# A change to a kernel

A Trainium2 kernel in raw Bass. Each change is traced through the code before it is run; then its result is given, and at the end why.

## The inputs

The reference program's inputs, by name, type and shape:

~~~text
x: float32 [8, 128, 256]
ctx_2048: float32 [8, 128, 256]
mask_BxS2_bk0: bool [8, 128]
L0_attn_W_attn: float32 [256, 768]
L0_attn_W_proj: float32 [256, 256]
L0_attn_lambda_q1: float32 [256]
L0_attn_lambda_k1: float32 [256]
L0_attn_lambda_q2: float32 [256]
L0_attn_lambda_k2: float32 [256]
L0_xattn_W_fc: float32 [256, 256]
L0_xattn_b_fc: float32 [256]
L0_xattn_W_q: float32 [256, 256]
L0_xattn_b_q: float32 [256]
L0_xattn_W_k: float32 [256, 256]
L0_xattn_b_k: float32 [256]
L0_xattn_W_v: float32 [256, 256, 1, 1]
L0_xattn_b_v: float32 [256]
L0_ffn_ln1_w: float32 [256]
L0_ffn_ln2_w: float32 [256]
L0_ffn_kv_d_w: float32 [256, 64]
L0_ffn_q_d_w: float32 [256, 64]
L0_ffn_k_u_w: float32 [64, 128]
L0_ffn_v_u_w: float32 [64, 256]
L0_ffn_q_u_w: float32 [64, 128]
L0_ffn_rope_k_w: float32 [256, 128]
L0_ffn_rope_q_w: float32 [64, 128]
L0_ffn_o_w: float32 [256, 256]
L0_ffn_sh_gate: float32 [256, 128]
L0_ffn_sh_up: float32 [256, 128]
L0_ffn_sh_down: float32 [128, 256]
L0_ffn_r_gate: float32 [7, 256, 128]
L0_ffn_r_up: float32 [7, 256, 128]
L0_ffn_r_down: float32 [7, 128, 256]
L0_ffn_router_w: float32 [256, 7]
L0_ffn_router_b: float32 [7]
L1_attn_Wq: float32 [256, 256]
L1_attn_Wk: float32 [256, 256]
L1_attn_Wv: float32 [256, 256]
L1_attn_Wo: float32 [256, 256]
L1_attn_gamma: float32 [16]
L1_attn_beta: float32 [16]
L1_ffn_router_w: float32 [64, 256]
L1_ffn_gate_up_proj: float32 [64, 128, 256]
L1_ffn_down_proj: float32 [64, 256, 64]
L1_ffn_shared_gate_w: float32 [64, 256]
L1_ffn_shared_up_w: float32 [64, 256]
L1_ffn_shared_down_w: float32 [256, 64]
L1_ffn_shared_expert_gate_w: float32 [1, 256]
~~~

## The kernel

This version passes the check below. Parts that the changes do not touch are left out, as marked.

~~~python
from contextlib import ExitStack
import numpy as np
import concourse.bass as bass
from concourse import mybir
F32 = mybir.dt.float32
BF16 = mybir.dt.bfloat16
F32R = mybir.dt.float32r
I32 = mybir.dt.int32
U8 = mybir.dt.uint8
ALU = mybir.AluOpType
ACT = mybir.ActivationFunctionType
AX_X = mybir.AxisListType.X
P = 128
NB = 8
D = 256
KC = D // P
GROUPS = 2
GB = NB // GROUPS
NH = 16
HD = D // NH
EPS = 1e-5
NEG = -1e30
LAT = 64
# ... lines 24 to 28 left out
C_ID, C_TRI, C_NEG, C_COS, C_SIN, C_MASK, C_SEL, C_PAR, C_ONE = 0, 128, 256, 384, 512, 640, 644, 646, 648
C_END = 650
WEIGHTS = {
# ... lines 32 to 38 left out
ROWS = {"bv": D, "rb": E0, "gb": 2 * HD}
class Phase:
    total = {}
    def __init__(self, name, fires, turns=NB):
        self.name, self.fires = name, fires
        self.base = dict(Phase.total)
        for s, n in fires.items():
            Phase.total[s] = Phase.total.get(s, 0) + n * turns
def build(nc, t_in, out):
    Phase.total = {}
    common = {"xt_ps": 1, "xt_sb": 1}
    attn = dict(common, v_ps=1, va_sb=1, mv_sb=1, s_ps=2, o_ps=1, ou_sb=1, on_ps=1, rec=1, o_sb=1, z_sb=1)
    norm = dict(bst=1, bag=1, bve=1, bpw=1, x_out=1)
    soft = dict(attn, mx=2, mt_ps=1, mt_sb=1, st_ps=1, exp=2)
# ... lines 53 to 64 stand in the diff
    ROUTE1 = Phase("route1", dict(rt_ps=2, rt_sb=2, ht_m=1, ht_h=1, ht=1, lg_ps=1, lg_sb=1), turns=GROUPS)
    RULE1 = Phase("rule1", dict(lg_e=1, r1=4, r2=1, r3=1, r4=1, r5=1, r6=1, r7=1, cb=1, cbt_ps=1, cbt_sb=1), turns=GROUPS)
    MOE1 = Phase("moe1", dict(bst=8, bag=8, bve=2, bpw=2, x_out=8), turns=1)
    ctx = ExitStack()
    with ctx:
        def sb(name, shape, dt=F32):
            return ctx.enter_context(nc.sbuf_tensor(name, shape, dt))
        def sem(name):
            return ctx.enter_context(nc.semaphore(name))
        X = sb("X", [P, NB, D])
# ... lines 75 to 80 left out
        W = {n: sb(n, [P, c]) for n, c in WEIGHTS.items()}
        R = {n: sb("row_" + n, [P, c]) for n, c in ROWS.items()}
        CONST = sb("CONST", [P, C_END])
# ... lines 84 to 88 left out
        identb = sb("identb", [P, P], BF16)
        negb = sb("negb", [P, P], BF16)
        negbT = sb("negbT", [P, P], BF16)
        neghalf = sb("neghalf", [P, 32])
        lam = sb("lam", [P, 8])
        ones = sb("ones", [P, P])
        lamp = sb("lamp", [P, 2, KC])
        qscale = sb("qscale", [P, 1])
        junk = sb("junk", [P, D])
        xcur = sb("xcur", [P, D])
        junk_a = sb("junk_a", [P, D])
        xT = sb("xT", [P, KC, P])
        rtT = sb("rtT", [P, KC, P])
        rT = sb("rT", [P, 2 * KC, P])
        latT = sb("latT", [P, P])
        stat = sb("stat", [P, 2, KC, P])
        raw = sb("raw", [P, KC, P])
        rope1 = sb("rope1", [P, 2 * KC, P])
        rope2 = sb("rope2", [P, 2 * KC, P])
# ... lines 108 to 115 left out
        rec = sb("rec", [P, NH])
# ... lines 117 to 131 left out
        fm1 = sb("fm1", [P, 2 * NH, HD])
        fm2 = sb("fm2", [P, 2 * NH, HD])
        fms = sb("fms", [P, 4, 2 * NH])
# ... lines 135 to 157 left out
        blkl = [sb(f"blkl{k}", [P, BLK], F32R) for k in range(2)]
        S = ctx.enter_context(nc.psum_tensor("S", [P, 2048], F32))
        T = [ctx.enter_context(nc.psum_tensor(f"T{k}", [P, 512], F32)) for k in range(2)]
        M = ctx.enter_context(nc.psum_tensor("M", [P, 512], F32))
# ... lines 162 to 167 stand in the diff
        sems = {n: sem("s_" + n) for n in names}
        s_x0, s_x1, s_ctxt, s_ctx, s_cst, s_row = sem("s_x0"), sem("s_x1"), sem("s_ctxt"), sem("s_ctx"), sem("s_cst"), sem("s_row")
        s_w = {n: sem("s_w_" + n) for n in ("a", "b", "c", "d", "e")}
# ... lines 171 to 176 stand in the diff
        s_wb = [sem("s_wb0"), sem("s_wb1")]
        s_bm, s_bh, s_bl = sem("s_bm"), sem("s_bh"), sem("s_bl")
        s_hm, s_hh, s_hl = sem("s_hm"), sem("s_hh"), sem("s_hl")
        s_gu, s_sil, s_h0, s_hid, s_dn = sem("s_gu"), sem("s_sil"), sem("s_h0"), sem("s_hid"), sem("s_dn")
        WGROUP = {"w0_v": "a", "w0_o": "a", "wx_fc": "b", "wx_q": "b", "wx_k": "b", "wx_v": "b",
                  "cols": "b", "wm_lat": "c", "wm_kx": "c", "wm_kr": "c", "wm_up": "c", "wm_qr": "c", "wm_o": "c",
                  "w_rt0": "d", "w1_qk": "e", "w1_v": "e", "w1_o": "e", "w_rt1": "e"}
        NW = {g: 16 * sum(1 for v in WGROUP.values() if v == g) for g in "abcde"}
        def wait(eng, ph, s, i, k=0, past=False):
            per = ph.fires.get(s, 0)
            if per == 0 and (k or not (isinstance(i, int) or past)):
                return
            if per == 0:
                i = 0
            v = ph.base.get(s, 0) + per * i + k
            if isinstance(v, int) and v <= 0:
                return
            eng.wait_ge(sems[s], v)
# ... lines 195 to 199 left out
        def router(old):
            if old and old[0] is MLA0:
                return (ROUTE0, old[1])
# ... lines 203 to 210 left out
        READ_BANKS = ((M[:, :], OB[:, :]), (T[1][:, :], sbank(3)))
        RT_BANKS = ((T[0][:, :], sbank(0)), (sbank(2), sbank(3)))
        LG_BANKS = (M, T[0])
        def wv(n, k=KC):
            return W[n][:, :].rearrange("p (k n) -> p k n", k=k)
# ... lines 216 to 219 left out
        t0 = T[0][:, :].rearrange("p (k t) -> p k t", t=P)
        t1 = T[1][:, :].rearrange("p (k t) -> p k t", t=P)
# ... lines 222 to 306 left out
        def blocks(eng, m, split, unit, early=False, low=None):
# ... lines 308 to 321 left out
            for n in range(2 * ((n_blocks - 2) // 2) + 1, n_blocks):
                nxt = (n + 1, (n + 1) % 2, (n + 1) // 2 + 1) if n + 1 < n_blocks else None
                block(n, u0 + 2 * n, n % 2, n // 2 + 1, nxt)
        def walk(turn, eng, start=None, rule=None, experts=None, last=None, early=None, readout=None):
            for name, chain in (("moe0", [ATTN0, XATTN0, MLA0]), ("moe1", [ATTN1])):
# ... lines 327 to 336 stand in the diff
                elif start is not None:
                    start(m)
                if rule is not None:
# ... lines 340 to 345 left out
        def _(pool):
# ... lines 347 to 360 left out
            def a0(ph, i):
                if "rms_p" in ph.fires:
                    power(ph, i, "rms_e", "rms_p", rms[:, 2:3], rms[:, 1:2])
            def low(ph, i):
                wait(pool, ph, "ht_m", i, 1)
                dst = HTl[:, :, i, :] if isinstance(i, int) else HTl[:, :, bass.ds(i, 1), :]
# ... lines 367 to 375 left out
            def d2(ph, i):
                if "bve" in ph.fires:
                    power(ph, i, "bve", "bpw", rstd[:, :], bve[:, :])
                if ph is MLA0:
# ... lines 380 to 382 left out
                    pool.tensor_tensor(H[:, i, :], z[:, :], hrm[:, 2:3].to_broadcast([P, D]), ALU.mult).then_inc(sems["hn"], 1)
            def last(ph):
                for h in range(2):
# ... lines 386 to 398 stand in the diff
                for g in range(GROUPS):
                    power(XATTN1, g, "bve", "bpw", rstd8[:, group(g)], bve8[:, group(g)], GB)
            walk(turn, pool, last=last, readout=readout)
        @block.scalar
        def _(act):
            def load_table(func, k):
                act.activation(loaded[:, k:k + 1], neghalf[:, 0:1], func, scale=-1.0)
# ... lines 406 to 411 stand in the diff
                apart(act, "act")
                act.activation(junk_a[:, :], X[:, i, :], ACT.Square, accum_out=rms[:, 0:1]).then_inc(sems["xc0"], 1)
            def scaled(ph, i):
                wait(act, ph, "rms_p", i, 1)
                wait(act, ph, "xt_ps", i)
                apart(act, "act")
                act.activation(xcur[:, :], X[:, i, :], ACT.Copy, scale=rms[:, 2:3]).then_inc(sems["xcur"], 1)
            def x_t(ph, i):
                if i == 0 and ph is XATTN0:
                    act.wait_ge(s_w["b"], NW["b"])
                wait(act, ph, "xt_ps", i, 1)
                src = M[:, 0:D].rearrange("p (k t) -> p k t", k=KC)
                if ph.name in XT_SCALE:
                    for k in range(KC):
                        ins = act.activation(xT[:, k, :], src[:, k, :], ACT.Copy, scale=col(XT_SCALE[ph.name] + k))
                    ins.then_inc(sems["xt_sb"], 1)
                else:
                    act.activation(xT[:, :, :], src, ACT.Copy).then_inc(sems["xt_sb"], 1)
            def head_pairs(i, src):
                for r_ in range(2):
                    ins = act.activation(mv[:, i % 2, :, r_, :], src, ACT.Copy,
                                         scale=CONST[:, C_MASK + r_:C_MASK + r_ + 1])
                ins.then_inc(sems["mv_sb"], 1)
            def head_pairs_and_one(i, src):
                for r_ in range(2):
                    ins = act.activation(mv[:, i % 2, :, r_, :], src, ACT.Identity,
                                         bias=CONST[:, C_ONE + r_:C_ONE + r_ + 1],
                                         scale=CONST[:, C_MASK + r_:C_MASK + r_ + 1])
                ins.then_inc(sems["mv_sb"], 1)
            def k_pairs(ph, i):
                if ph is ATTN0:
                    wait(act, ph, "k_ps", i, 1)
                    wait(act, ph, "st_ps", i - 1)
                    head_pairs_and_one(i, t0[:, KC:2 * KC, :])
                if ph is MLA0:
                    wait(act, ph, "k_sb", i, 1)
                    wait(act, ph, "st_ps", i - 1)
                    head_pairs_and_one(i, raw[:, :, :])
                if ph is XATTN0:
                    wait(act, ph, "k_ps", i, 1)
                    wait(act, ph, "st_ps", i - 1)
                    for c_ in range(KC):
                        for r_ in range(2):
# ... lines 455 to 468 stand in the diff
                for k in range(KC):
                    ins = act.activation(rT[:, KC + k, :], t1[:, KC + k, :], ACT.Relu, bias=col(FB + k))
                ins.then_inc(sems["rc_sb"], 1)
# ... lines 472 to 480 left out
                act.activation(latT[:, :], M[:, 256:256 + P], ACT.Copy).then_inc(sems["lat_sb"], 1)
# ... lines 482 to 491 left out
                act.activation(stat[:, i % 2, :, :], t1[:, KC:2 * KC, :], ACT.Copy).then_inc(sems["qk_a"], 1)
            def weigh(ph, i, h):
                hs = slice(8 * h, 8 * h + 8)
                if ph is ATTN1:
                    wait(act, ph, "sub", i, h + 1)
                    wait(act, ph, "o_ps", i)
                    act.activation(PT[:, hs, :], SM[:, hs, :], ACT.Square, scale=0.25).then_inc(sems["exp"], 1)
                else:
                    wait(act, ph, "st_ps", i, 1)
                    wait(act, ph, "o_ps", i)
                    act.activation(PT[:, hs, :], S[:, 1024 * h:1024 * h + 1024].rearrange("p (h t) -> p h t", h=8), ACT.Exp,
                                   scale=1.0 if ph is ATTN0 else 0.25).then_inc(sems["exp"], 1)
# ... lines 504 to 507 left out
            def map_square(ph, i):
                wait(act, ph, "fm_c", i, 1)
                act.activation(fm2[:, :, :], fm1[:, :, :], ACT.Square).then_inc(sems["fm_q"], 1)
            def map_root(ph, i):
                wait(act, ph, "fm_e", i, 1)
                act.activation(fms[:, 3, :], fms[:, 2, :], ACT.Sqrt).then_inc(sems["fm_p"], 1)
            def o_t(ph, i):
                wait(act, ph, "ot_ps", i, 1)
                act.activation(OT[:, :, :], OB[:, 0:D], ACT.Copy).then_inc(sems["ot_sb"], 1)
# ... lines 517 to 549 left out
            def experts(m, name):
                def hidden_high(half, u):
# ... lines 552 to 554 left out
                    act.activation(hidh[half][:, :], hidm[half][:, :], ACT.Copy).then_inc(s_hh, 1)
# ... lines 556 to 558 left out
                        act.wait_ge(s_hid, u - 1)
                    act.activation(sil[half][:, :], T[half][:, :], ACT.Silu).then_inc(s_sil, 1)
                    hidden_high(half, u)
# ... lines 562 to 621 stand in the diff
                               ACT.Copy).then_inc(sems[sb_], 1)
            def first_group():
                for h in range(2):
                    pair_tokens(XATTN1, "xt_ps", "xt_sb", X_BANKS, 0, h)
                load_table(ACT.Exp, 2)
# ... lines 627 to 662 left out
        def _(dve):
# ... lines 664 to 682 left out
            def a0(ph, i):
                if "rms_e" in ph.fires:
                    wait(dve, ph, "xc0", i, 1)
                    wait(dve, ph, "rms_p", i)
                    dve.tensor_scalar(rms[:, 1:2], rms[:, 0:1], 1.0 / D, EPS, ALU.mult, ALU.add).then_inc(sems["rms_e"], 1)
            def reference_features(ph, i):
                wait(dve, ph, "rn_ps", i, 1)
                wait(dve, ph, "st_ps", i - 1)
                dve.tensor_tensor(stat[:, i % 2, :, :], t1[:, KC:2 * KC, :],
                                  W["cols"][:, QB:QB + KC].unsqueeze(2).to_broadcast([P, KC, P]), ALU.add).then_inc(sems["qk_a"], 1)
# ... lines 693 to 708 stand in the diff
                wait(dve, ph, "ht", i)
                dve.tensor_scalar(xm[:, :, :].bitcast(I32), rtT[:, :, :].bitcast(I32), HIGH, None,
                                  ALU.bitwise_and).then_inc(sems["ht_m"], 1)
            def logits(ph, i):
                if i == 0:
                    dve.wait_ge(s_row, 16 * len(ROWS))
                wait(dve, ph, "lg_ps", i, 1)
                dve.tensor_tensor(lg0[:, i, :], T[1][:, 256:256 + E0], R["rb"][:, :], ALU.add).then_inc(sems["lg_sb"], 1)
            def feature_map(ph, i, part):
# ... lines 718 to 739 stand in the diff
                    wait(dve, ph, "fm_v", i, 1)
                    dve.tensor_scalar(fms[:, 2, :], fms[:, 1, :], 1.0 / HD, EPS, ALU.mult, ALU.add).then_inc(sems["fm_e"], 1)
                if part == 2:
                    wait(dve, ph, "fm_p", i, 1)
# ... lines 744 to 749 stand in the diff
            def rule0(ph):
                dve.wait_ge(s_pinit, N_INIT)
                wait(dve, ph, "lg_e", 0, 1)
                dve.tensor_scalar(es[:, :, 0:7], ex[:, :, 0:7], 1.0, None, ALU.add).then_inc(sems["r1"], 1)
# ... lines 754 to 803 left out
            def maxima(ph, i):
                if ph is ATTN0 and i == 0:
                    dve.wait_ge(s_pinit, N_INIT)
                for h in range(2):
                    wait(dve, ph, "s_ps", i, h + 1)
                    wait(dve, ph, "mt_ps", i)
                    dve.tensor_reduce(mxp[:, :, 2 * h:2 * h + 2, :].rearrange("p c g (r z) -> p g c r z", z=HD)[:, :, :, :, 0],
                                      S[:, 1024 * h:1024 * h + 1024].rearrange("p (g c r t) -> p g c r t", g=2, c=KC, r=2),
                                      AX_X, ALU.max).then_inc(sems["mx"], 1)
            def maxima_t(ph, i):
                wait(dve, ph, "mt_ps", i, 1)
                wait(dve, ph, "st_ps", i)
                for r_ in range(2):
                    ins = dve.scalar_tensor_tensor(moved[:, :, r_, :], in0=S[:, 0:KC * P].rearrange("p (c t) -> p c t", c=KC),
# ... lines 818 to 823 stand in the diff
                den = ob[:, :, HD:HD + 1]
                if ph is ATTN1:
                    dve.tensor_scalar(mx[:, :], den, EPS, None, ALU.add).then_inc(sems["ze"], 1)
                    wait(dve, ph, "ze", i, 1)
                    den = mx[:, :]
                dve.reciprocal(rec[:, :], den).then_inc(sems["rec"], 1)
                wait(dve, ph, "rec", i, 1)
                wait(dve, ph, "z_sb", i)
                dve.tensor_tensor(O[:, :].rearrange("p (h d) -> p h d", h=NH), ob[:, :, 0:HD],
                                  rec[:, :].unsqueeze(2).to_broadcast([P, NH, HD]), ALU.mult).then_inc(sems["o_sb"], 1)
            def o_t(ph, i):
                wait(dve, ph, "ot_ps", i, 1)
                dve.tensor_copy(OT[:, :, :], OB[:, 0:D].rearrange("p (k t) -> p k t", k=KC)).then_inc(sems["ot_sb"], 1)
# ... lines 837 to 844 left out
            def x_out(ph, i):
                wait(dve, ph, "bpw", i, 1)
                dve.tensor_scalar(X[:, i, :], z[:, :], bag[:, 0:1], rstd[:, 0:1], ALU.subtract, ALU.mult).then_inc(sems["x_out"], 1)
# ... lines 848 to 896 left out
                        dve.tensor_scalar(hid0[half][:, :], ub[half][:, :], m["scale"], None, ALU.mult).then_inc(s_h0, 1)
# ... lines 898 to 901 left out
                        dve.scalar_tensor_tensor(hid0[half][:, :], in0=ub[half][:, :], scalar=m["scale"],
                                                 in1=wb[slot][:, 512 * half:512 * half + 512],
                                                 op0=ALU.mult, op1=ALU.mult).then_inc(s_h0, 1)
# ... lines 905 to 920 left out
            def last(ph):
# ... lines 922 to 926 left out
                                          ALU.subtract, ALU.mult).then_inc(sems["x_out"], 1)
                for h in range(2):
# ... lines 929 to 935 left out
                    dve.tensor_scalar(bve8[:, 4 * h:4 * h + 4], bag8[:, 4 * h:4 * h + 4, 1], EPS, None, ALU.add).then_inc(sems["bve"], 1)
# ... lines 937 to 939 left out
                if ph is MOE0:
                    dve.wait_ge(s_mk, 16)
                    dve.tensor_copy(MK[:, :, :].rearrange("p b t -> p (b t)"), MKU[:, :].bitcast(U8)).then_inc(s_init, 1)
# ... lines 943 to 985 stand in the diff
                                  ALU.max).then_inc(sems["mxr"], 1)
                wait(dve, XATTN1, "mxr", g, 1)
                dve.tensor_scalar(mx8[:, 1, group(g)], mx8[:, 0, group(g)], -1.0 / 16, None, ALU.mult).then_inc(sems["mx"], 1)
            def read_and_add(g):
                wait(dve, XATTN1, "exp", g, 1)
                dve.reciprocal(rc8[:, 1, group(g)], rc8[:, 0, group(g)]).then_inc(sems["rec"], 1)
                wait(dve, XATTN1, "rec", g, 1)
                dve.tensor_tensor(rc8[:, 2, group(g)], rc8[:, 1, group(g)], VALID[:, group(g)], ALU.mult).then_inc(sems["rv"], 1)
                wait(dve, XATTN1, "rv", g, 1)
                for b_ in range(GB):
                    wait(dve, XATTN1, "pr_ps", g, b_ // 2 + 1)
                    n, bank = GB * g + b_, READ_BANKS[g][b_ // 2]
# ... lines 998 to 1011 left out
                                      ALU.subtract, ALU.mult).then_inc(sems["x_out"], 1)
# ... lines 1013 to 1044 left out
        def _(pe):
            pe.wait_ge(s_cst, 16)
            def mm(out_, lhsT, rhs, start=True, stop=True, **kw):
                return pe.matmul(out_, lhsT, rhs, start=start, stop=stop, **kw)
            def over_k(out_, lhsT, rhs):
                for k in range(KC):
                    ins = mm(out_, lhsT(k), rhs(k), start=(k == 0), stop=(k == KC - 1))
                return ins
            def a0(ph, i):
                if ph is ATTN0:
                    pe.wait_ge(s_x0, 16)
                    if i >= 2:
                        pe.wait_ge(s_x1, 16)
                if ph is XATTN0:
                    wait(pe, ATTN0, "x_out", i, 1)
                if ph is MLA0:
                    wait(pe, ph, "xcur", i, 1)
                if ph is ATTN1:
                    wait(pe, MOE0, "x_out", 0, i + 1)
                wait(pe, ph, "va_sb", i)
                wait(pe, ph, "xt_sb", i)
                src = xcur if ph is MLA0 else X[:, i, :]
                for k in range(KC):
                    ins = pe.transpose(M[:, k * P:k * P + P], src[:, k * P:k * P + P], ident)
                ins.then_inc(sems["xt_ps"], 1)
            def free0(ph, i):
                wait(pe, ph, "mv_sb", i)
                wait(pe, ph, "qk_a", i)
                wait(pe, ph, "rope_a", i)
            def columns(bank, c0, w, src):
                for c_ in range(KC):
                    ins = over_k(bank[:, c0 + c_, :], lambda k: w[:, k, c_ * P:c_ * P + P], src)
                return ins
# ... lines 1078 to 1086 left out
                    columns(t0, KC, w[:, :, 256:512], lambda k: xT[:, k, :]).then_inc(sems["k_ps"], 1)
# ... lines 1088 to 1098 left out
                    over_k(M[:, 256:256 + P], lambda k: lt[:, k, :], lambda k: xT[:, k, :]).then_inc(sems["lat_ps"], 1)
            def f2(ph, i):
                if ph is ATTN0:
                    if i == 0:
                        pe.wait_ge(s_w["a"], NW["a"])
                    v = wv("w0_v")
                    over_k(M[:, 256:512], lambda k: xT[:, k, :], lambda k: v[:, k, :]).then_inc(sems["v_ps"], 1)
                if ph is XATTN0:
                    wait(pe, ph, "rc_sb", i, 1)
                    free0(ph, i)
                    columns(t0, KC, wv("wx_k"), lambda k: rT[:, KC + k, :]).then_inc(sems["k_ps"], 1)
# ... lines 1110 to 1132 stand in the diff
                        pe.wait_ge(s_wq, 16)
                    wait(pe, ph, "mv_sb", i, 1)
                    w = wv("w0_qk")
                    columns(t0, 0, w[:, :, 0:256], lambda k: xT[:, k, :]).then_inc(sems["q_ps"], 1)
                    return
                if ph is XATTN0:
                    wait(pe, ph, "rf_sb", i, 1)
                    columns(t1, KC, wv("wx_q"), lambda k: rT[:, k, :]).then_inc(sems["q_ps"], 1)
                    for k in range(KC):
                        ins = pe.transpose(t1[:, k, :], rT[:, k, :], ident)
# ... lines 1143 to 1161 stand in the diff
                y = fm1[:, :, :].rearrange("p h d -> p (h d)")
                for c_ in range(4):
                    ins = pe.transpose(T[1][:, c_ * P:c_ * P + P], y[:, c_ * P:c_ * P + P], ident)
                ins.then_inc(sems["yt_ps"], 1)
            def scores_of(ph, i):
                wait(pe, ph, "mv_sb", i, 1)
                wait(pe, ph, "q_sb" if ph is MLA0 else "qk_a", i, 1)
# ... lines 1169 to 1177 left out
                for c_ in range(KC):
                    for g, rows in enumerate(QUADS):
                        ins = mm(S[:, 512 * g + 256 * c_:512 * g + 256 * c_ + 256], stat[rows, i % 2, c_, :], mv[rows, i % 2, c_, :, :],
                                 start=ph is not MLA0, stop=ph is not MLA0 or c_ == KC - 1)
                        if c_ == KC - 1 and g % 2:
                            ins.then_inc(sems["s_ps"], 1)
            def maxima_t(ph, i):
                wait(pe, ph, "mx", i, 2)
# ... lines 1186 to 1197 stand in the diff
                            n0 = 512 * g + 256 * c_ + P * r_
                            ins = mm(S[:, n0:n0 + P], mv[rows, i % 2, c_, r_, :], moved[rows, c_, r_, :],
                                     start=ph is not MLA0, stop=ph is not MLA0 or (r_ == 1 and c_ == KC - 1))
                ins.then_inc(sems["st_ps"], 1)
# ... lines 1202 to 1214 left out
            def o_t(ph, i):
                if "ot_ps" not in ph.fires:
                    return
                wait(pe, ph, "o_sb", i, 1)
                for k in range(KC):
                    ins = pe.transpose(OB[:, k * P:k * P + P], O[:, k * P:k * P + P], ident)
                ins.then_inc(sems["ot_ps"], 1)
# ... lines 1222 to 1227 left out
            def rule(ph):
                cbs = cbs0 if ph is RULE0 else cbs1
                wait(pe, ph, "z_sb", 0, past=True)
                for i in range(NB):
# ... lines 1232 to 1235 left out
                    bank = (OB, T[1])[i // 4]
# ... lines 1237 to 1313 left out
            def router_xt(ph, i, after):
# ... lines 1315 to 1317 left out
                else:
                    wait(pe, MLA0, "rope_b", NB)
                wait(pe, ph, "lg_sb", i)
                for k in range(KC):
                    ins = pe.transpose(t1[:, k, :], H[:, i, k * P:k * P + P], ident)
                ins.then_inc(sems["rt_ps"], 1)
            def logits(ph, i):
                if i == 0:
                    pe.wait_ge(s_w["d"], NW["d"])
# ... lines 1327 to 1371 stand in the diff
                if after:
# ... lines 1373 to 1379 stand in the diff
                if rt and not now:
                    for j in ((0, 1) if before else (2,)):
                        residual(rt[0], j)
            def tokensT(g, banks, done):
                for h in range(2):
                    wait(pe, *done, GB * g + 2 * h + 2)
                    bank = banks[g][h].rearrange("p (k b t) -> p k b t", k=KC, b=2)
                    for b_ in range(2):
                        for k in range(KC):
# ... lines 1389 to 1395 stand in the diff
            def scores(g):
                wait(pe, XATTN1, "xt_sb", g, 2)
                wait(pe, ATTN1, "sub", NB)
                pe.wait_ge(s_mk2, 1)
                mm(sbank(g), identb[:, :], MKN[:, group(g), :], stop=False)
# ... lines 1401 to 1483 left out
        src = plain if plain is not None else roped
# ... lines 1485 to 1491 left out
    up = np.zeros((P, 3, D), np.float32)
# ... lines 1493 to 1546 left out
~~~

## The check

Each version is built for the chip and then run in the instruction-level simulator with its race detector on. The run must end, and the outputs must be finite and agree with the reference within bounds. A version can fail by a data race, a semaphore race, a deadlock, NaN or inf, wrong values, a read of memory that it has not written, or a refusal by the build. The simulator fills memory that was never written with NaN and refuses most reads of bytes that still belong to an earlier tile. The race detector takes semaphore waits and drains, with what follows from them, as order. Queue order serves between TensorE's matmuls and transposes, except in the row-tile case below; on another engine it does not order a compute instruction's write after an earlier compute instruction's read, whatever the distance. It also counts as data races, when nothing orders them, two engines on one PSUM bank and 32-partition quadrant, reads included; two matmuls from different row tiles of one tiling mode into one bank and quadrant; and two Pool instructions in which different Q7 cores both read or both write the same 16 partitions, the cores being counted from each operand's start partition. A wait on an engine's compute instruction covers its earlier compute instructions. Most reads of SBUF or PSUM bytes last written under another tensor's name are refused, padding included.

## Change 1, to the kernel above

~~~diff
--- before.py
+++ after.py
@@ -53,12 +53,12 @@
     proj = dict(ot_ps=1, ot_sb=1, pr_ps=1)
     ATTN0 = Phase("attn0", dict(soft, **norm, k_ps=1, q_ps=1, qk_a=1, **proj))
     XATTN0 = Phase("xattn0", dict(soft, **norm, fc_ps=1, rc_sb=1, rf_ps=1, rf_sb=1, k_ps=1, q_ps=1, rn_ps=1, qk_a=1, xbv=1, x_ref=1))
-    MLA0 = Phase("mla0", dict(soft, rms_e=1, rms_p=1, xc0=1, xcur=1, lat_ps=1, lat_sb=1, rot_ps=1, qk_ps=1, rope_a=1, rope_b=1,
+    MLA0 = Phase("mla0", dict(soft, rms_e=1, rms_p=1, xc0=1, xcur=1, lat_ps=1, lat_sb=1, k_ps=1, q_ps=1, rope_a=1, rope_b=1,
                               k_sb=1, q_sb=1, hsq=1, hms=1, hpw=1, hn=1, xh=1, **proj))
     ROUTE0 = Phase("route0", dict(rt_ps=1, rt_sb=1, ht_m=1, ht_h=1, ht=1, lg_ps=1, lg_sb=1))
     RULE0 = Phase("rule0", dict(lg_e=1, r1=1, r2=1, r3=8, r4=1, r5=1, r6=1, cb=1, cbt_ps=2, cbt_sb=2), turns=1)
     MOE0 = Phase("moe0", dict(bst=8, bag=8, bve=2, bpw=2, x_out=8), turns=1)
-    ATTN1 = Phase("attn1", dict(attn, **norm, fm_g=1, fm_b=1, fm_s=1, fm_c=1, fm_q=1, fm_v=1, fm_e=1, fm_p=1, fm_r=1, fm_y=1, yt_ps=1,
+    ATTN1 = Phase("attn1", dict(attn, **norm, fm_c=1, fm_q=1, fm_v=1, fm_e=1, fm_p=1, fm_r=1, fm_y=1, yt_ps=1,
                                 qk_ps=1, qk_a=1, sub=2, exp=2, ze=1, **proj))
     XATTN1 = Phase("xattn1", dict(xt_ps=2, xt_sb=2, s_ps=1, mxr=1, mx=1, exp=1, pt_ps=1, pt_a=1, pr_ps=2, rec=1, rv=1,
                                   z_sb=4, bst=4, bag=4, bve=1, bpw=1, x_out=4), turns=GROUPS)
@@ -162,6 +162,7 @@
         OB = ctx.enter_context(nc.psum_tensor("OB", [P, 512], F32))
         N_INIT = 20
         QUADS = [slice(32 * g, 32 * g + 32) for g in range(4)]
+        LO, HI = slice(0, LAT), slice(LAT, P)
         ident = CONST[:, C_ID:C_ID + P]
         tri = CONST[:, C_TRI:C_TRI + P]
         names = sorted(Phase.total)
@@ -171,6 +172,7 @@
         s_wlam, s_wk, s_wq = sem("s_wlam"), sem("s_wk"), sem("s_wq")
         s_negt = sem("s_negt")
         s_mk, s_mk2 = sem("s_mk"), sem("s_mk2")
+        s_beta, s_gain, s_sum, s_fold = sem("s_beta"), sem("s_gain"), sem("s_sum"), sem("s_fold")
         s_init, s_pinit, s_lam, s_lame, s_lamp = sem("s_init"), sem("s_pinit"), sem("s_lam"), sem("s_lame"), sem("s_lamp")
         s_cbd, s_out = [sem("s_cbd0"), sem("s_cbd1")], sem("s_out")
         s_blk = [sem("s_blk0"), sem("s_blk1")]
@@ -327,10 +329,10 @@
                 seq = [(ph, i) for ph in chain for i in range(NB)]
                 def batch(n):
                     return seq[n] if 0 <= n < len(seq) else None
-                for n in range(-1, len(seq) + 2):
+                for n in range(-2, len(seq) + 2):
                     if n == len(seq) and name == "moe1" and early is not None:
                         early()
-                    turn(batch(n), batch(n - 1), batch(n + 1), batch(n - 2))
+                    turn(batch(n), batch(n - 1), batch(n + 1), batch(n - 2), batch(n + 2), batch(n - 3))
                 m = MOES[name]
                 if name == "moe1" and readout is not None:
                     readout()
@@ -386,13 +388,13 @@
                     wait(pool, ph, "bve", 0, h + 1)
                     pool.tensor_tensor(rstd8[:, 4 * h:4 * h + 4], bve8[:, 4 * h:4 * h + 4], neghalf[:, 0:4],
                                        ALU.pow).then_inc(sems["bpw"], 1)
-            def turn(now, before, after, old):
-                if after and after[0] is MLA0:
-                    a0(*after)
+            def turn(now, before, after, old, far, older):
                 if after and after[0] is XATTN0:
                     plus_bias(*after)
                 if router(old):
                     low(*router(old))
+                if far and far[0] is MLA0:
+                    a0(*far)
                 if before:
                     d2(*before)
             def readout():
@@ -406,6 +408,8 @@
             act.wait_ge(s_pinit, 1)
             load_table(ACT.Exp, 0)
             act.wait_ge(s_cst, 16)
+            act.wait_ge(s_lam, 4)
+            act.activation(lam[:, 2:4], lam[:, 0:2], ACT.Exp).then_inc(s_lame, 1)
             def square(ph, i):
                 wait(act, XATTN0, "x_out", i, 1)
                 wait(act, ph, "rms_e", i)
@@ -455,14 +459,6 @@
                             ins = act.activation(mv[:, i % 2, c_, r_, :], t0[:, KC + c_, :], ACT.Identity,
                                                  bias=col(KBM + 2 * c_ + r_), scale=CONST[:, C_MASK + r_:C_MASK + r_ + 1])
                     ins.then_inc(sems["mv_sb"], 1)
-            def q_stat(ph, i):
-                wait(act, ph, "q_ps", i, 1)
-                wait(act, ph, "st_ps", i - 1)
-                if i == 0:
-                    act.wait_ge(s_lam, 4)
-                    act.activation(lam[:, 2:4], lam[:, 0:2], ACT.Exp).then_inc(s_lame, 1)
-                    act.wait_ge(s_lam, 6)
-                act.activation(stat[:, i % 2, :, :], t0[:, 0:KC, :], ACT.Copy, scale=qscale[:, 0:1]).then_inc(sems["qk_a"], 1)
             def context_features(ph, i):
                 wait(act, ph, "fc_ps", i, 1)
                 wait(act, ph, "v_ps", i)
@@ -562,60 +558,55 @@
                 blocks(act, m, splitter(m), unit)
                 if name == "moe0":
                     load_table(ACT.Sqrt, 1)
-            def maps(now, before, after):
-                if after:
-                    x_t(*after)
+            def maps(now, before, after, far):
+                if before:
+                    weigh(*before, 1)
                 if now:
                     y(*now)
-                if before:
-                    weigh(*before, 1)
                 if before and not now:
                     first_group()
+                if after:
+                    map_square(*after)
                 if before:
                     outputs(*before)
                 if after:
+                    map_root(*after)
                     values(*after)
-                    map_square(*after)
                 if before:
                     o_t(*before)
+                if far:
+                    x_t(*far)
                 if now:
                     weigh(*now, 0)
-                if after:
-                    map_root(*after)
-            def turn(now, before, after, old):
-                if ATTN1 in [t_[0] for t_ in (now, before, after) if t_]:
-                    maps(now, before, after)
+            def turn(now, before, after, old, far, older):
+                if ATTN1 in [t_[0] for t_ in (now, before, after, far) if t_]:
+                    maps(now, before, after, far)
                     return
-                nxt = after[0] if after else None
-                if nxt is MLA0:
-                    square(*after)
+                nxt, ahead = after[0] if after else None, far and far[0] is MLA0
                 if now:
                     values(*now)
-                if nxt is MLA0:
-                    scaled(*after)
-                if nxt in (ATTN0, XATTN0):
+                if after:
                     x_t(*after)
                 if before:
                     outputs(*before)
                 if nxt is MLA0:
-                    x_t(*after)
                     latent(*after)
                 if nxt is XATTN0:
                     context_features(*after)
+                if ahead:
+                    square(*far)
                 if after:
                     k_pairs(*after)
                 if nxt is XATTN0:
                     token_features(*after)
                 if now:
                     weigh(*now, 0)
+                    weigh(*now, 1)
                 if router(old):
                     router_xt(*router(old))
-                if now:
-                    weigh(*now, 1)
-                if router(old):
                     high(*router(old))
-                if nxt is ATTN0:
-                    q_stat(*after)
+                if ahead:
+                    scaled(*far)
             def pair_tokens(ph, ps, sb_, banks, g, h):
                 wait(act, ph, ps, g, h + 1)
                 act.activation(tokT[:, :, pair(g, h), :], banks[g][h].rearrange("p (k b t) -> p k b t", k=KC, b=2),
@@ -693,16 +684,19 @@
                 wait(dve, ph, "xbv", i, 1)
                 dve.tensor_tensor(X[:, i, :], T[1][:, 0:D], X[:, i, :], ALU.add).then_inc(sems["x_ref"], 1)
             def rope(ph, i):
-                for s, tb, cc, dst in ((1, t1, C_SIN, rope2), (0, t0, C_COS, rope1)):
-                    wait(dve, ph, "qk_ps" if s == 0 else "rot_ps", i, 1)
-                    dve.tensor_tensor(dst[:, :, :], tb, CONST[:, cc:cc + P].unsqueeze(1).to_broadcast([P, 2 * KC, P]),
-                                      ALU.mult).then_inc(sems["rope_a" if s == 0 else "rope_b"], 1)
+                both = CONST[:, C_COS:C_COS + 2 * P].rearrange("p (w t) -> p w t", w=2).unsqueeze(2).to_broadcast([P, 2, KC, P])
+                def rotated(bank, dst, s_in, s_out_):
+                    wait(dve, ph, s_in, i, 1)
+                    dve.tensor_tensor(dst[:, :, :].rearrange("p (w c) t -> p w c t", w=2),
+                                      bank.rearrange("p (w c) t -> p w c t", w=2), both, ALU.mult).then_inc(sems[s_out_], 1)
+                rotated(t0, rope1, "k_ps", "rope_a")
+                rotated(t1, rope2, "q_ps", "rope_b")
                 wait(dve, ph, "rope_a", i, 1)
                 wait(dve, ph, "rope_b", i, 1)
                 wait(dve, ph, "mv_sb", i)
                 wait(dve, ph, "st_ps", i - 1)
-                dve.tensor_tensor(raw[:, :, :], rope1[:, KC:2 * KC, :], rope2[:, KC:2 * KC, :], ALU.add).then_inc(sems["k_sb"], 1)
-                dve.tensor_tensor(stat[:, i % 2, :, :], rope1[:, 0:KC, :], rope2[:, 0:KC, :], ALU.add).then_inc(sems["q_sb"], 1)
+                dve.tensor_tensor(raw[:, :, :], rope1[:, 0:KC, :], rope1[:, KC:2 * KC, :], ALU.add).then_inc(sems["k_sb"], 1)
+                dve.tensor_tensor(stat[:, i % 2, :, :], rope2[:, 0:KC, :], rope2[:, KC:2 * KC, :], ALU.add).then_inc(sems["q_sb"], 1)
             def bits(ph, i):
                 wait(dve, ph, "rt_sb", i, 1)
                 wait(dve, ph, "ht_h", i)
@@ -718,22 +712,11 @@
                 if ph is not ATTN1:
                     return
                 src = T[0][:, :].rearrange("p (h d) -> p h d", d=HD)
-                def g(c_):
-                    return R["gb"][:, c_ * HD:c_ * HD + HD].unsqueeze(1).to_broadcast([P, 2 * NH, HD])
-                def per_head(k):
-                    return fms[:, k, :].unsqueeze(2).to_broadcast([P, 2 * NH, HD])
                 if part == 0:
                     wait(dve, ph, "qk_ps", i, 1)
                     wait(dve, ph, "fm_q", i)
                     wait(dve, ph, "yt_ps", i)
-                    dve.tensor_tensor(fm1[:, :, :], src, g(0), ALU.mult).then_inc(sems["fm_g"], 1)
-                    wait(dve, ph, "fm_g", i, 1)
-                    dve.tensor_tensor(fm2[:, :, :], fm1[:, :, :], g(1), ALU.add).then_inc(sems["fm_b"], 1)
-                    wait(dve, ph, "fm_b", i, 1)
-                    dve.tensor_reduce(fms[:, 0, :], fm2[:, :, :], AX_X, ALU.add).then_inc(sems["fm_s"], 1)
-                    wait(dve, ph, "fm_s", i, 1)
-                    dve.scalar_tensor_tensor(fm1[:, :, :], in0=per_head(0), scalar=-1.0 / HD, in1=fm2[:, :, :],
-                                             op0=ALU.mult, op1=ALU.add).then_inc(sems["fm_c"], 1)
+                    dve.tensor_tensor(fm1[:, :, :], src, per_dim(1), ALU.add).then_inc(sems["fm_c"], 1)
                 if part == 1:
                     wait(dve, ph, "fm_q", i, 1)
                     dve.tensor_reduce(fms[:, 1, :], fm2[:, :, :], AX_X, ALU.add).then_inc(sems["fm_v"], 1)
@@ -744,6 +727,29 @@
                     dve.reciprocal(fms[:, 0, :], fms[:, 3, :]).then_inc(sems["fm_r"], 1)
                     wait(dve, ph, "fm_r", i, 1)
                     dve.tensor_tensor(fm1[:, :, :], fm1[:, :, :], per_head(0), ALU.mult).then_inc(sems["fm_y"], 1)
+            def per_dim(c_):
+                return R["gb"][:, c_ * HD:c_ * HD + HD].unsqueeze(1).to_broadcast([P, 2 * NH, HD])
+            def per_head(k):
+                return fms[:, k, :].unsqueeze(2).to_broadcast([P, 2 * NH, HD])
+            def centred(step):
+                k = step // 3
+                w = W["w1_qk"][:, 512 * k:512 * k + 512].rearrange("p (h d) -> p h d", d=HD)
+                if step == 0:
+                    dve.wait_ge(s_row, 16 * len(ROWS))
+                    dve.wait_ge(s_w["e"], NW["e"])
+                    dve.tensor_reduce(rec[:, 0:1], R["gb"][:, HD:2 * HD], AX_X, ALU.add).then_inc(s_beta, 1)
+                    dve.wait_ge(s_beta, 1)
+                    dve.scalar_tensor_tensor(R["gb"][:, HD:2 * HD], in0=rec[:, 0:1].to_broadcast([P, HD]), scalar=-1.0 / HD,
+                                             in1=R["gb"][:, HD:2 * HD], op0=ALU.mult, op1=ALU.add).then_inc(s_beta, 1)
+                if step % 3 == 0:
+                    dve.tensor_tensor(fm1[:, :, :], w, per_dim(0), ALU.mult).then_inc(s_gain, 1)
+                if step % 3 == 1:
+                    dve.wait_ge(s_gain, k + 1)
+                    dve.tensor_reduce(fms[:, 0, :], fm1[:, :, :], AX_X, ALU.add).then_inc(s_sum, 1)
+                if step % 3 == 2:
+                    dve.wait_ge(s_sum, k + 1)
+                    dve.scalar_tensor_tensor(w, in0=per_head(0), scalar=-1.0 / HD, in1=fm1[:, :, :],
+                                             op0=ALU.mult, op1=ALU.add).then_inc(s_fold, 1)
             def rule(ph):
                 if ph is RULE0:
                     rule0(ph)
@@ -818,6 +824,10 @@
                                                    scalar=CONST[:, C_PAR + r_:C_PAR + r_ + 1], in1=stat[:, i % 2, :, :],
                                                    op0=ALU.mult, op1=ALU.add)
                 ins.then_inc(sems["mt_sb"], 1)
+            def q_stat(ph, i):
+                wait(dve, ph, "q_ps", i, 1)
+                wait(dve, ph, "st_ps", i - 1)
+                dve.tensor_scalar(stat[:, i % 2, :, :], t0[:, 0:KC, :], qscale[:, 0:1], None, ALU.mult).then_inc(sems["qk_a"], 1)
             def divided(ph, i):
                 ob = OB[:, :].rearrange("p (h d) -> p h d", h=NH)
                 wait(dve, ph, "on_ps", i, 1)
@@ -943,43 +953,52 @@
                     dve.wait_ge(s_init, 4)
                     dve.tensor_reduce(VALID[:, :], MK[:, :, :], AX_X, ALU.max)
                     dve.tensor_scalar(MKN[:, :, :], MK[:, :, :], -NEG, NEG, ALU.mult, ALU.add).then_inc(s_mk2, 1)
-            def turn(now, before, after, old):
-                if old and "x_out" in old[0].fires:
-                    x_out(*old)
-                if ATTN1 in [t_[0] for t_ in (now, before, after) if t_]:
+            def turn(now, before, after, old, far, older):
+                if ATTN1 in [t_[0] for t_ in (now, before, after, far) if t_]:
                     if after:
                         feature_map(*after, 0)
+                    if old:
+                        x_out(*old)
+                    if after:
+                        feature_map(*after, 1)
                     if before:
                         divided(*before)
+                    if after:
+                        feature_map(*after, 2)
                     if now:
                         masked(*now, 0)
-                    if after:
-                        feature_map(*after, 1)
-                        feature_map(*after, 2)
-                    if now:
                         masked(*now, 1)
                     if before:
                         d2(*before)
                     return
-                if after:
-                    a0(*after)
                 if now:
                     maxima(*now)
+                if before and router(older):
+                    logits(*router(older))
+                if old and "x_out" in old[0].fires:
+                    x_out(*old)
+                if now:
                     maxima_t(*now)
                 if before:
                     divided(*before)
                 if after and after[0] is MLA0:
                     rope(*after)
+                if far and far[0] is MLA0:
+                    a0(*far)
                 if before and before[0] is not XATTN0:
                     o_t(*before)
+                if after and after[0] is ATTN0:
+                    q_stat(*after)
                 if router(old):
                     bits(*router(old))
                 if before:
                     d2(*before)
-                if router(old):
+                if router(old) and not now:
                     logits(*router(old))
                 if after and after[0] is XATTN0:
                     reference_features(*after)
+                if now and now[0] is XATTN0 and now[1] < 3 * KC:
+                    centred(now[1])
             def maximum(g):
                 wait(dve, XATTN1, "s_ps", g, 1)
                 dve.tensor_reduce(mx8[:, 0, group(g)], sbank(g).rearrange("p (b t) -> p b t", t=P), AX_X,
@@ -1110,23 +1129,29 @@
                     wait(pe, ph, "xt_sb", i, 1)
                     columns(t1, 0, wv("wx_fc"), lambda k: xT[:, k, :]).then_inc(sems["rf_ps"], 1)
                 if ph is MLA0:
-                    kx, up = wv("wm_kx"), wv("wm_up", 3)
-                    free0(ph, i)
+                    up = wv("wm_up", 3)
+                    wait(pe, ph, "lat_sb", i, 1)
                     wait(pe, ph, "rope_b", i)
                     wait(pe, XATTN0, "x_ref", NB)
                     wait(pe, ROUTE0, "lg_sb", i - 3)
-                    columns(t1, KC, wv("wm_kr"), lambda k: xT[:, k, :])
-                    wait(pe, ph, "lat_sb", i, 1)
-                    for c_ in range(KC):
-                        ins = mm(t1[:, c_, :], W["wm_qr"][:, c_ * P:c_ * P + P], latT[:, :])
-                    ins.then_inc(sems["rot_ps"], 1)
                     for c_ in range(KC):
                         cs = slice(c_ * P, c_ * P + P)
+                        ins = mm(t0[:, c_, :], up[LO, 0, cs], latT[LO, :], start=False, stop=c_ == KC - 1, skip_group_check=True)
+                        mm(t1[:, KC + c_, :], W["wm_qr"][HI, cs], latT[HI, :])
+                    ins.then_inc(sems["k_ps"], 1)
+                    mm(M[:, 256:512], latT[LO, :], up[LO, 2, :]).then_inc(sems["v_ps"], 1)
+                    for c_ in range(KC):
+                        ins = mm(t1[:, c_, :], up[HI, 1, c_ * P:c_ * P + P], latT[HI, :])
+                    ins.then_inc(sems["q_ps"], 1)
+            def keys(ph, i):
+                if ph is not MLA0:
+                    return
+                free0(ph, i)
+                for part, w in enumerate((wv("wm_kx"), wv("wm_kr"))):
+                    for c_ in range(KC):
                         for k in range(KC):
-                            mm(t0[:, KC + c_, :], kx[:, k, cs], xT[:, k, :], start=(k == 0), stop=False)
-                        mm(t0[:, KC + c_, :], up[:, 0, cs], latT[:, :], start=False)
-                        ins = mm(t0[:, c_, :], up[:, 1, cs], latT[:, :])
-                    ins.then_inc(sems["qk_ps"], 1)
+                            mm(t0[:, KC * part + c_, :], w[:, k, c_ * P:c_ * P + P], xT[:, k, :],
+                               start=(part == c_ == k == 0), stop=False, skip_group_check=True)
             def f3(ph, i):
                 if ph is ATTN0:
                     if i == 0:
@@ -1143,19 +1168,21 @@
                     ins.then_inc(sems["rn_ps"], 1)
             def f4(ph, i):
                 if ph is MLA0:
-                    mm(M[:, 256:512], latT[:, :], wv("wm_up", 3)[:, 2, :]).then_inc(sems["v_ps"], 1)
                     return
                 if ph is XATTN0:
                     v = wv("wx_v")
                     over_k(M[:, 256:512], lambda k: rT[:, KC + k, :], lambda k: v[:, k, :]).then_inc(sems["v_ps"], 1)
-            def qkv(ph, i):
+            def qk(ph, i):
                 if i == 0:
                     pe.wait_ge(s_w["e"], NW["e"])
-                w, v = wv("w1_qk"), wv("w1_v")
+                    pe.wait_ge(s_fold, KC)
+                w = wv("w1_qk")
                 wait(pe, ph, "xt_sb", i, 1)
-                wait(pe, ph, "fm_g", i)
+                wait(pe, ph, "fm_c", i)
                 over_k(T[0][:, :], lambda k: xT[:, k, :], lambda k: w[:, k, :]).then_inc(sems["qk_ps"], 1)
-                over_k(M[:, 256:512], lambda k: xT[:, k, :], lambda k: v[:, k, :]).then_inc(sems["v_ps"], 1)
+            def v(ph, i):
+                w = wv("w1_v")
+                over_k(M[:, 256:512], lambda k: xT[:, k, :], lambda k: w[:, k, :]).then_inc(sems["v_ps"], 1)
             def y(ph, i):
                 wait(pe, ph, "fm_y", i, 1)
                 wait(pe, ph, "qk_a", i)
@@ -1186,12 +1213,14 @@
                 for c_ in range(KC):
                     ins = pe.transpose(S[:, P * c_:P * c_ + P], mxp[:, c_, :, :].rearrange("p g j -> p (g j)"), ident)
                 ins.then_inc(sems["mt_ps"], 1)
+            def causal_t(ph, i):
+                if ph is MLA0:
+                    pe.wait_ge(s_negt, 1)
+                    wait(pe, ph, "mt_sb", i, 1)
+                    for g in range(4):
+                        mm(S[:, 512 * g:512 * g + 512], identb[:, :], negbT[:, :].unsqueeze(1).to_broadcast([P, 4, P]), stop=False)
             def scores_t(ph, i):
                 wait(pe, ph, "mt_sb", i, 1)
-                if ph is MLA0:
-                    pe.wait_ge(s_negt, 1)
-                    for g in range(4):
-                        mm(S[:, 512 * g:512 * g + 512], identb[:, :], negbT[:, :].unsqueeze(1).to_broadcast([P, 4, P]), stop=False)
                 for c_ in range(KC):
                     for r_ in range(2):
                         for g, rows in enumerate(QUADS):
@@ -1327,45 +1356,55 @@
                 w = wv("w_rt0")
                 wait(pe, ph, "rt_sb", i, 1)
                 over_k(T[1][:, 256:256 + E0], lambda k: rtT[:, k, :], lambda k: w[:, k, :]).then_inc(sems["lg_ps"], 1)
-            def maps(now, before, after):
-                if after:
-                    a0(*after)
+            def maps(now, before, after, far):
                 if now:
                     y(*now)
                 if after:
-                    qkv(*after)
+                    qk(*after)
                 if before:
                     weighted(*before)
                 if now:
                     scores_of(*now)
                 if before:
                     outputs(*before)
+                if after:
+                    v(*after)
+                if before:
                     o_t(*before)
+                if far:
+                    a0(*far)
+                if before:
                     project(*before)
-            def turn(now, before, after, old):
-                if ATTN1 in [t_[0] for t_ in (now, before, after) if t_]:
-                    maps(now, before, after)
+            def turn(now, before, after, old, far, older):
+                if ATTN1 in [t_[0] for t_ in (now, before, after, far) if t_]:
+                    maps(now, before, after, far)
                     return
-                rt, late = router(old), after and after[0] is MLA0
+                rt = router(old)
                 if now:
                     scores_of(*now)
-                if after and not late:
+                if before and router(older):
+                    logits(*router(older))
+                if after:
                     a0(*after)
                 if before:
                     weighted(*before)
-                if late:
-                    a0(*after)
                 if after:
                     f1(*after)
+                    keys(*after)
                 if now:
                     maxima_t(*now)
                 if before:
                     outputs(*before)
                 if after:
                     f2(*after)
+                early_o = before and now and now[0] is MLA0
+                if now:
+                    causal_t(*now)
+                if early_o:
+                    o_t(*before)
                 if now:
                     scores_t(*now)
-                if before:
+                if before and not early_o:
                     o_t(*before)
                 if rt:
                     router_xt(*rt, after)
@@ -1373,7 +1412,7 @@
                     f3(*after)
                 if before:
                     project(*before)
-                if rt:
+                if rt and not now:
                     logits(*rt)
                 if after:
                     f4(*after)
@@ -1389,7 +1428,7 @@
                             ins = pe.transpose(bank[:, k, b_, :], X[:, GB * g + 2 * h + b_, k * P:k * P + P], ident)
                     yield ins
             def early():
-                wait(pe, ATTN1, "fm_g", NB)
+                wait(pe, ATTN1, "fm_c", NB)
                 wait(pe, ATTN1, "qk_a", NB)
                 for ins in tokensT(0, X_BANKS, (ATTN1, "x_out", 0)):
                     ins.then_inc(sems["xt_ps"], 1)
~~~

### Trace

1. The diff in order.
 - Phases: MLA0 swaps rot_ps/qk_ps for k_ps/q_ps; ATTN1 drops fm_g, fm_b and fm_s.
 - LO/HI are partitions 0-63 and 64-127; s_beta, s_gain, s_sum and s_fold are new.
 - The walk starts at -2 and passes far and older.
 - Pool: the MLA0 power runs for far.
 - ACT: Exp of lam moves before the walk; q_stat leaves; maps and turn are reordered.
 - DVE: rope pairs t0→rope1 and t1→rope2; feature_map shrinks; centred rewrites w1_qk using fm1, fms, rec and gb; q_stat arrives; turn is reordered.
 - PE: MLA0 f2 is split with keys; qkv becomes qk and v; causal_t and delayed logits appear; early waits on fm_c.

2. PSUM bits in t0. In keys only part=c_=k=0 has start=True. It clears T[0]'s bank; the other first writes find clear bits and overwrite, and each k=1 adds. f2 then adds `up[LO, 0, cs]` into t0[:, 0:2] with start=False, bits set. This follows the Trainium skill's PSUM page. t0[0:2] is the cosine part and t0[2:4] the sine part; `both` gives C_COS then C_SIN, and raw adds the halves. In t1, q's cosine part is 0:2 and its sine part 2:4. The arithmetic matches the old form if up and wm_qr are zero outside their halves; the packing lines are left out.

3. Do the row tiles meet in a bank? LO writes T[0] and M, HI writes T[1]. No LO/HI pair shares a bank. k_ps sits on the last LO write to t0, q_ps on the last HI write to t1, and each DVE read follows its own count.

4. Is t1 free for f2? At i=5 it waits rope_b for five turns, x_ref 8, and lg_sb 2. That turn has now=4, old=2, older=1, so logits(1) has been issued and DVE reads it early. logits(2) comes next turn. In the tail, turn 24 does logits(5) and then logits(6), turn 25 logits(7): all eight run once on both engines. rtT is rewritten only after rt_ps of the new transposes, which are queued behind the old logits.

5. MLA0 runahead. Turn 14 has far=MLA0 0. square needs XATTN0 x_out 0, issued at DVE turn 10. xc0, rms_e, rms_p and xcur follow within turn 14, and PE needs xcur in turn 15. In DVE, rope(after) precedes a0(far); ACT square precedes k_pairs, so no wait cycle forms. rms[:,2] is rewritten behind a chain from square(i), which covers scaled(i-1).

6. ATTN1 trips. n=-2 transposes tile 0 and x_t reads it; n=-1 does qk(0) and v(0). At n=3, PE runs y(3), qk(4), weighted(2), scores_of(3), outputs(2), v(4), o_t(2), a0(5), project(2). a0(5) waits va_sb 5, from values(4), which needs map_root(4), from fm_e, from fm_q, from qk(4), all issued earlier. Project's ot_sb needs ot_ps and v_ps, also earlier.

7. centred. Step 0 waits for rows and group e. It writes rec[:,0:1]; the last reader, divided for ATTN0 7, is covered by the ot_ps wait in o_t. Next turn's divided rewrites rec after mx→mt_ps has covered the centred read. Steps 0-2 produce s_gain, s_sum and s_fold 1; steps 3-5 bring them to 2. fm1 reuse at step 3 is covered by that turn's mx→mt_ps. PE waits s_fold 2 before w1_qk, so qk_ps also orders gb and fm1 for feature_map. Removing the head mean from W·gain and from beta equals the old subtraction.

8. fm2 is now written only by ACT after fm_c(i+1), which covers DVE's fm_v(i) read. T[0] is released by fm_c, its only reader. Both close.

9. causal_t: it waits mt_sb, so the transposed maxima in S are consumed before the four banks are overwritten. o_t between it and scores_t uses OB. early_o needs o_sb from divided, which in DVE follows only maxima_t(now).

10. The removed q_stat took three waits beyond q_ps and st_ps: s_lam 4 before Exp, the s_lame increment, and `act.wait_ge(s_lam, 6)` before qscale was read. The first two move before ACT's walk. Is the third kept? The new DVE body is
 `wait(dve, ph, "q_ps", i, 1)`, `wait(dve, ph, "st_ps", i - 1)`, then a tensor_scalar reading `qscale[:, 0:1]`. No s_lam wait appears in any added line.

11. Is qscale ordered by anything else at turn -1, i=0? st_ps with i-1 gives a value below zero and returns. q_ps 1 comes from PE f3, which waits s_wq and mv_sb 1. mv_sb comes from ACT after the Exp, so it covers DVE up to s_lam 4 only. Increments 5 and 6 follow that Exp, and no printed wait carries them. DVE has no maxima, divided or o_t at this turn.

12. If the qscale write is DVE's own, does queue order serve? The Trainium skill's VectorE page says the DRAIN does not make a same-engine read-after-write safe, and that a [P,1] operand is read stale without a semaphore. If another engine writes it, nothing orders the pair either. The writer's lines (possibly 664-682) are left out; a self-wait on 6 there would close this, but none is printed.

13. The stat slot in q_stat: st_ps i-1 covers item i-2's readers, and free0's qk_a guards t0. Only qscale stays open.

14. Weighing: the banks, the logits delay, the runahead and the folding close by named waits. The read of qscale has lost its s_lam 6 wait and gained none, from the first tile on. The forecast is an unordered write and read of qscale, with a setup self-wait in the omitted lines as the main way to a pass.

Verdict before the run: it fails with a data race (chance of passing: 46 in 100).

### Result

The version failed with a data race.

~~~text
RaceCondition: Single-core race (core 0)
READ(qscale) without proper synchronization with prior op WRITE(qscale) which is DVE instruction #10, but this READ is only synchronized with DVE instructions through #9.
Prior Instruction I-1585 : DVE TensorScalarPtr wait:S[s_init]>=3 out=[dt.float32@qscale_set:[[1, 128], [1, 1]]] in=[dt.float32@CONST_set+645:[[650, 128], [1, 1]], dt.float32@lam_set+5:[[8, 128], [1, 1]], dt.float32@CONST_set+644:[[650, 128], [1, 1]]] op0=AluOpType.mult reverse0=False op1=AluOpType.add reverse1=False apply_transpose=False is_tensor_scalar_addr=False is_scalar_tensor_tensor=True is_tensor_tensor_scan=False negate_second_output=False  update:S[s_lam]++1
Current Instruction I-1587 : DVE TensorScalarPtr wait:S[s_q_ps]>=1 out=[dt.float32@stat_set:[[512, 128], [1, 256]]] in=[dt.float32@T0_set:[[512, 128], [1, 256]], dt.float32@qscale_set:[[1, 128], [1, 1]]] op0=AluOpType.mult reverse0=False op1=AluOpType.bypass reverse1=False apply_transpose=False is_tensor_scalar_addr=False is_scalar_tensor_tensor=False is_tensor_tensor_scan=False negate_second_output=False  update:S[s_qk_a]++1
~~~

## Trying a fix

Steps 10 to 12 found this fault: the write is DVE instruction #10, which raises s_lam, and the read is q_stat's tensor_scalar, synchronized only through #9. The repair restores the wait for s_lam at 6, now on DVE, before the first read of qscale at i equal to 0.

~~~diff
--- before.py
+++ after.py
@@ -828,4 +828,6 @@
                 wait(dve, ph, "q_ps", i, 1)
                 wait(dve, ph, "st_ps", i - 1)
+                if i == 0:
+                    dve.wait_ge(s_lam, 6)
                 dve.tensor_scalar(stat[:, i % 2, :, :], t0[:, 0:KC, :], qscale[:, 0:1], None, ALU.mult).then_inc(sems["qk_a"], 1)
             def divided(ph, i):
~~~

The wait on s_lam 6 is the one the passing version used before reading qscale, and the writer precedes the reader on DVE, so it cannot block itself. Later turns follow the same wait. The count is unchanged by the diff. The risk is a second fault hidden behind this early one: row tiles, the folding of w1_qk, or the reordered walk, whose partly omitted lines leave some doubt. Chance of passing: 77 in 100.

The patched version passed the check.

The pass confirms that the restored wait for `s_lam` at 6 closes the race, and that no second fault hid behind it in this check; the patched version was not run on a chip. The patch cures the fault: the read now waits for the completion of the write it needs. It gives up no part of the change, and the printed lines show no other place to mend.

## Why change 1 failed

The deciding rule is the check's: waits and drains, with what follows from them, count as order, and queue order on the vector engine does not cover this read. Before the change, `act.wait_ge(s_lam, 6)` stood ahead of the scalar engine's read of `qscale[:, 0:1]`, so the setup write was covered.

A chip can be exposed too. The Trainium skill's VectorE page says the per-op DRAIN does not make a same-engine read-after-write safe, and reports a [P,1] scalar operand read stale when no semaphore separates two consecutive ops. If `q_ps` is already met, no semaphore holds this read back. The same page says that one intervening DVE op removes the stale read, and the setup lines around the write are left out. This pair was not run on a chip.

The trace in hindsight. The forecast before the run was right, and by the real cause. Steps 10 to 12 decided it.

Step 10 miscounts: "took three waits beyond q_ps and st_ps". The removed code has two such waits, s_lam 4 and s_lam 6, plus one increment of s_lame. Its last sentence, "No s_lam wait appears in any added line", is also false as written: the diff adds `act.wait_ge(s_lam, 4)` before ACT's walk. What holds is that no added line waits for s_lam 6 and no added DVE line waits on s_lam.

Step 6 does not mention n=9, which has `old`. There `older` is ATTN1 item 6 as well; it has no effect, since `before` is None.

Step 9 says that `divided` "in DVE follows only maxima_t(now)". In DVE's `turn`, `maxima(*now)`, the delayed `logits` and `x_out(*old)` can stand before it too. The patched version keeps that order and ends.

Steps 11 and 12 left the writer open, since its setup lines are left out. The result settles it: the writer is DVE's own, and no self-wait reaches it. The message does not say which wait gives the cover that the read does have. Step 2 left the weight packing open; the patched version keeps that code and gives right values.

To carry over. When a computation moves to another engine, list every wait its old body made, one-time waits under `if i == 0` included, and check that each, or another wait or drain from which it follows, still stands before the moved read. On VectorE a value written earlier on the same queue also needs such order, from a semaphore wait or a drain; the place in the queue is not enough.
